# A change to a kernel

A Trainium2 kernel in raw Bass for eight cores. Each change is traced through the code before it is run; then its result is given, and at the end why.

## The inputs

From the reference program:

~~~python
kernel_name = 'mk_recurrent_d1_jaxref_2048_cbf732'
def setup_inputs(seed: int = 0):
    np.random.seed(seed)
    _w = jnp.asarray
    def _L0_attn_setup():
        import jax, jax.numpy as jnp
        import numpy as np
        D_MODEL = 2048
        NHEAD = 16
        LN_EPS = 1e-05
        key = jax.random.key(seed)
        ks = jax.random.split(key, 6)
        scale = 1.0 / np.sqrt(D_MODEL)
        return {'x': jax.random.normal(ks[0], (4, 4096, D_MODEL), dtype=jnp.float32), 'Wq': jax.random.normal(ks[1], (D_MODEL, D_MODEL), dtype=jnp.float32) * scale, 'Wv': jax.random.normal(ks[2], (D_MODEL, D_MODEL), dtype=jnp.float32) * scale, 'Wg': jax.random.normal(ks[3], (D_MODEL, D_MODEL), dtype=jnp.float32) * scale, 'Wo': jax.random.normal(ks[4], (D_MODEL, D_MODEL), dtype=jnp.float32) * scale, 'beta': jnp.full((NHEAD,), -0.2, dtype=jnp.float32), 'ln_g': jnp.ones((D_MODEL,), dtype=jnp.float32), 'ln_b': jnp.zeros((D_MODEL,), dtype=jnp.float32)}
    _L0_attn_in = _L0_attn_setup()
    def _L0_ffn_setup():
        import jax, jax.numpy as jnp
        import numpy as np
        DIM = 2048
        INNER = 4 * DIM
        EPS = 1e-05
        def simple_rms_norm(x):
            d = x.shape[-1]
            n = jnp.linalg.norm(x, axis=-1, keepdims=True)
            return x / jnp.maximum(n, 1e-12) * jnp.sqrt(jnp.asarray(d, x.dtype))
        def activation_quant(x):
            scale = 127.0 / jnp.clip(jnp.max(jnp.abs(x), axis=-1, keepdims=True), EPS)
            return jnp.clip(jnp.round(x * scale), -128, 127) / scale
        def weight_quant(w):
            scale = 1.0 / jnp.clip(jnp.mean(jnp.abs(w)), EPS)
            return jnp.clip(jnp.round(w * scale), -1, 1) / scale
        def ste(x, q):
            return x + jax.lax.stop_gradient(q - x)
        def bitlinear158(x, w):
            xn = simple_rms_norm(x)
            xq = ste(xn, activation_quant(xn))
            wq = ste(w, weight_quant(w))
            return jnp.einsum('bsi,oi->bso', xq, wq)
        key = jax.random.key(seed)
        k1, k2, k3 = jax.random.split(key, 3)
        x = jax.random.normal(k1, (4, 2048, DIM), dtype=jnp.float32)
        w1 = jax.random.normal(k2, (INNER, DIM), dtype=jnp.float32) * DIM ** (-0.5)
        w2 = jax.random.normal(k3, (DIM, INNER), dtype=jnp.float32) * INNER ** (-0.5)
        return {'x': x, 'w1': w1, 'w2': w2}
    _L0_ffn_in = _L0_ffn_setup()
    _d = {
        "L0_attn_x": _L0_attn_in["x"],
        "L0_attn_Wq": _L0_attn_in["Wq"],
        "L0_attn_Wv": _L0_attn_in["Wv"],
        "L0_attn_Wg": _L0_attn_in["Wg"],
        "L0_attn_Wo": _L0_attn_in["Wo"],
        "L0_attn_beta": _L0_attn_in["beta"],
        "L0_attn_ln_g": _L0_attn_in["ln_g"],
        "L0_attn_ln_b": _L0_attn_in["ln_b"],
        "L0_ffn_w1": _L0_ffn_in["w1"],
        "L0_ffn_w2": _L0_ffn_in["w2"],
    }
    _x0 = _d["L0_attn_x"]
    _d["L0_attn_x"] = jax.random.normal(jax.random.fold_in(jax.random.key(seed), 1), (2, 16384, 2048), dtype=_x0.dtype)
    del _x0
    return _d
~~~

## The kernel

This version passes the check below. Parts that the changes do not touch are left out, as marked.

~~~python
import numpy as np
import ml_dtypes
import concourse.bass as bass
import concourse.mybir as mybir
from concourse.bass_utils import run_bass_kernel_spmd
from contextlib import ExitStack
F32 = mybir.dt.float32
BF16 = mybir.dt.bfloat16
FP16 = mybir.dt.float16
FP8 = mybir.dt.float8e4
AF = mybir.ActivationFunctionType
ALU = mybir.AluOpType
AX = mybir.AxisListType
D = 2048
INNER = 8192
# ... lines 16 to 26 left out
Q, GV, GG, GO = 0, 1, 2, 3
NRING = 5
# ... lines 29 to 31 left out
NF1 = 61
TURN0 = [0, 1, 2, 3, 4, 5, 6, 7, 12, 13, 14, 15, 8, 9, 10, 11]
WG_OF = [3, 4, 6, 7, 5, 0, 1, 2]
P1, P2, P3, P4, P5, P6, P7 = 1, 2, 3, 4, 5, 6, 7
ORDER = (P1, P2, P6, P5, P7, P4, P3)
# ... lines 37 to 44 stand in the diff
    def up(self, *name, k=1):
        self.n += k
        if name:
            self.table[name] = self.n
        return k
    def mark(self, *name):
        self.table[name] = self.n
    def at(self, *name):
        return self.table.get(name, 1)
def share(total, s, steps=64):
    return range(total * s // steps, total * (s + 1) // steps)
def base_of(table, stage):
    return sum(table.get(k, 0) for k in STAGES[:STAGES.index(stage)])
def weight_tasks(hf, st, s):
    out = []
    for kind, table, unit0 in (("a", ABS1, 0), ("q", QUANT1, 0), ("a", ABS2, 64)):
        first, last = 0, 64
        if (hf, st) == (1, Q):
            first, last = (0, 30) if kind == "a" else (38, 64)
        elif (hf, st) == (1, GO) and kind == "a":
            first, last = 0, 44
        if first <= s < last:
            out += [(kind, unit0 + base_of(table, (hf, st)) + u) for u in share(table.get((hf, st), 0), s - first, last - first)]
# ... lines 68 to 70 left out
def steps(hf, st):
    if hf == 0 and st == Q:
        return q0_steps()
    if hf == 0 and st == GV:
        return [(c, 2 * hp + n) for hp in range(2) for c in range(16) for n in range(2)]
    return [(c, n) for c in range(16) for n in range(4)]
def pieces():
    out = []
    for hf, st in STAGES:
        out += [(hf, st, q) for q in range(32 if (hf, st) == (0, GV) else 16)]
    return out
PIECES = pieces()
RING = {p: r for r, p in enumerate(PIECES)}
def piece_at(hf, st, s):
    return RING[hf, st, s // 2 if (hf, st) == (0, GV) else s // 4]
def out_order(hf):
    if hf == 0:
        first = [(o, t) for t8 in (0, 8) for o in (0, 1) for t in range(t8, t8 + 8, 2)]
# ... lines 89 to 92 left out
def weight_slots():
    slot, before, held, nxt = [], [], {}, 0
    for r, (hf, st, q) in enumerate(PIECES):
# ... lines 96 to 115 left out
def _program(nc, tables):
    def dt(name, shape, dtyp, kind):
        return nc.dram_tensor(name, shape, dtyp, kind=kind).ap()
# ... lines 119 to 136 left out
    with ExitStack() as ctx:
        base = (nc.sbuf_base + 63) // 64 * 64
        spot = [0]
        def at(name, width, dtyp, off):
            return nc.alloc_sbuf_tensor_at(name, [128, width], dtyp, offset=base + off)
# ... lines 142 to 208 left out
        ones = small("ones", 128)
# ... lines 210 to 240 left out
        wcol = small("wcol", 8)
        assert OSM + spot[0] <= 212800, spot[0]
        ps = [ctx.enter_context(nc.psum_tensor(f"ps{i}", [128, 512], F32)) for i in range(8)]
        psb = [t.bitcast(BF16) for t in ps]
        psh = [t.bitcast(FP16) for t in ps]
        def tally(name):
            return Tally(ctx.enter_context(nc.semaphore(name)), tables.setdefault(name, {}))
        T = tally("t_done")
        V = tally("v_done")
# ... lines 250 to 286 left out
        tasks = {}
        order_bg = []
        for hf, st in STAGES:
            for s in range(64):
                for t in weight_tasks(hf, st, s):
# ... lines 292 to 300 stand in the diff
        def bg_free(b, g):
            if g >= 2:
                if order_bg[g - 2][0] == "a":
# ... lines 304 to 310 left out
        def place(blk, k, jj):
            return TURN0.index(jj) if (blk, k) == (0, 0) else 32 * blk + 16 * k + jj
        def units_of(piece):
            return [(QS[j % 2], QS[j % 2].at("u", j)) for j in (8 * piece + 6, 8 * piece + 7)]
        def sync(b):
# ... lines 316 to 328 left out
            def load_bg(g, unit):
# ... lines 330 to 332 left out
                elif g in (g_half1, g_half1 + 1):
                    b.wait_ge(T.sem, T.at("mm", 0, GO, 63))
                b.dma_start(out=bg[g % 2][:, :], in_=w12_d[unit]).then_inc(bg_loaded(g).sem, bg_loaded(g).up("bg", g, k=16))
            def load_pair(g):
                tb, p = divmod(g, 4)
                for k, i in enumerate(pair_tiles(g)):
                    if tb > 0:
                        b.wait_ge(T.sem, T.at("pfree", g - 4))
                    elif k == 0:
                        b.wait_ge(T.sem, T.at("mm", 1, GG, 63))
# ... lines 343 to 352 left out
            for s in range(1, 64, 2):
                k = s // 2 % 2
                b.wait_ge(S.sem, S.at("ev", 0, GG, s))
                b.dma_start(out=g_d[s // 4, :, 1024 * (s // 2 % 2):1024 * (s // 2 % 2) + 1024], in_=gst[k][:, :]
                            ).then_inc(GS[k].sem, GS[k].up("g", s, k=16))
            def load_gate(q):
                c, n = q % 16, q // 16
                if q >= 8:
                    b.wait_ge(V.sem, V.at("yg", 0, q - 8))
                if q == 0:
                    b.wait_ge(T.sem, T.at("pz", NPT // 4 - 1))
                    b.wait_ge(T.sem, T.at("ztr"))
                    for k in range(2):
# ... lines 366 to 371 stand in the diff
                        for g in range(4):
# ... lines 373 to 382 stand in the diff
                    for i in range(16, 32):
                        if i + 2 < 32:
                            load_x(i + 2)
                        store_xq(i)
            def load_w1(w):
# ... lines 388 to 393 left out
                elif w >= 4:
                    b.wait_ge(T.sem, T.at("mm", 1, GO, 63))
                elif w >= 2:
                    b.wait_ge(T.sem, T.at("blk", RING[1, GO, 8]))
# ... lines 398 to 403 left out
            for chunk in range(32):
                tb, ic = divmod(chunk, 8)
                while nw < 7 * chunk + 7:
# ... lines 407 to 414 left out
            def load_h(g):
# ... lines 416 to 418 left out
                if g < 2:
                    b.wait_ge(V.sem, V.at("bg", len(order_bg) - 2 + (len(order_bg) + g) % 2))
# ... lines 421 to 491 left out
        def pool(b):
            def load_w(r):
                hf, st, piece = PIECES[r]
                if wprev[r] is not None:
                    b.wait_ge(T.sem, T.at("blk", wprev[r]))
                elif r >= NRING and hf == 0:
                    b.wait_ge(S.sem, S.at("abs", 39))
                elif r >= NRING:
                    b.wait_ge(V.sem, V.at("yg", 1, 63))
                b.dma_start(out=wr[wslot[r]][:, :], in_=W_d[st][piece % 16]
                            ).then_inc(RG[wslot[r]].sem, RG[wslot[r]].up("w", r, k=16))
# ... lines 503 to 517 left out
            def store_units(*key):
                for g, kind, unit in tasks.get(key, ()):
                    if kind == "q":
                        store_unit(unit)
            def subtract_mean(q):
                c, n = q % 16, q // 16
                b.wait_ge(V.sem, V.at("ymean", 0, n))
                if q >= 2:
                    b.wait_ge(V.sem, V.at("nrm2", 0, q - 2))
                b.wait_ge(V.sem, V.at("yb", 0, c, n))
                b.tensor_tensor(nrm0[q % 2][:, :], y_at(c, n), tok(sumy, n), ALU.subtract).then_inc(G.sem, G.up("nrm1", 0, q))
            for r in range(NRING):
                load_w(r)
            for i in range(NPF):
                load_pref(i)
            nxt = NRING
            for blk in range(32):
                if blk >= 5:
                    for i in range(4 * (blk - 5) + NPF, min(NPT, 4 * (blk - 5) + NPF + 4)):
# ... lines 537 to 547 stand in the diff
                        b.tensor_tensor(tok(sumq, n), tok(sumq, n), sqt[s % 2][:, :], ALU.add
                                        ).then_inc(G.sem, G.up("sumq", hf, s))
                    if st != GO:
                        limit = r_now + NRING if s % (2 if (hf, st) == (0, GV) else 4) == 0 else 0
                    else:
                        limit = RING[hf, GO, 0] + {0: 9, 15 + 8 * (hf == 0): 13, 31: 16, 47: 19}.get(s, 0)
                    while nxt < min(len(PIECES), limit):
                        load_w(nxt)
                        nxt += 1
# ... lines 557 to 563 stand in the diff
            def load_bg(g, unit):
                bg_free(b, g)
                b.dma_start(out=bg[g % 2][:, :], in_=w12_d[unit]).then_inc(bg_loaded(g).sem, bg_loaded(g).up("bg", g, k=16))
# ... lines 567 to 574 left out
            for d in range(64):
                for g, kind, unit in tasks.get(("f1", d), ()):
                    load_bg(g, unit)
                if d > 0:
                    store_h(d - 1, 0)
                    store_h(d - 1, 1)
                    store_units("f1", d - 1)
# ... lines 582 to 608 left out
        def fin_place(f):
            seg, q = divmod(f, 8)
            blk, op = divmod(seg, 2)
            which, pr = divmod(q, 2)
# ... lines 613 to 615 left out
        def make_sums(b, own):
            def sums(g):
                p = g % 4
                if g >= 4:
                    b.wait_ge(T.sem, T.at("pfree", g - 4))
                for k in range(2):
                    b.wait_ge(TL[2 * p + k].sem, TL[2 * p + k].at("t", g))
                b.tensor_tensor(S1[p][:, :], T2[p][:, 0:1024], T2[p][:, 1024:2048], ALU.add).then_inc(V.sem, V.up("S1", g))
                own()
                b.tensor_tensor(S2[p][:, :], S1[p][:, :], T1[p][:, 0:1024], ALU.subtract).then_inc(V.sem, V.up("S2", g))
                b.tensor_tensor(T2[p][:, 0:1024], T1[p][:, 0:1024], T2[p][:, 0:1024], ALU.subtract).then_inc(V.sem, V.up("S3", g))
                own()
                b.tensor_tensor(S4[p][:, :], T1[p][:, 1024:2048], S2[p][:, :], ALU.subtract).then_inc(V.sem, V.up("S4", g))
            return sums
        def vector(b):
            def own():
                b.wait_ge(V.sem, V.n)
            sums = make_sums(b, own)
            b.memset(ones[:, :], 1.0).then_inc(V.sem, V.up())
            b.memset(cons[:, 0:1], LN_EPS).then_inc(V.sem, V.up())
            b.memset(cons[:, 1:2], MAGIC).then_inc(V.sem, V.up("init"))
            def x_tile(i):
# ... lines 638 to 653 left out
                b.tensor_scalar(aq[:, 0:1], col(AM, i), AMIN, 1.0 / 127.0, ALU.max, ALU.mult).then_inc(V.sem, V.up())
# ... lines 655 to 660 left out
                b.tensor_scalar(of(xqm, i)[:, :], x[:, :], aq[:, 1:2], OFF, ALU.mult, ALU.add).then_inc(V.sem, V.up("xqm", i))
            def x_scales():
# ... lines 663 to 668 left out
                b.scalar_tensor_tensor(n2, VX[:, :], float(D), n2, ALU.mult, ALU.mult).then_inc(V.sem, V.up())
# ... lines 670 to 674 left out
                b.scalar_tensor_tensor(E1[:, :], n2, 0.5, E1[:, :], ALU.mult, ALU.mult).then_inc(V.sem, V.up())
                own()
                b.scalar_tensor_tensor(nr, nr, 0.5, E1[:, :], ALU.mult, ALU.add).then_inc(V.sem, V.up())
# ... lines 678 to 681 left out
                b.tensor_tensor(E1[:, :], AM[:, :], RS[:, :], ALU.mult).then_inc(V.sem, V.up())
                own()
                b.scalar_tensor_tensor(E1[:, :], nr, SQD, E1[:, :], ALU.mult, ALU.mult).then_inc(V.sem, V.up())
                own()
                b.tensor_scalar(E1[:, :], E1[:, :], 1e-5, 1.0 / 127.0, ALU.max, ALU.mult).then_inc(V.sem, V.up())
            def pref_group(g):
# ... lines 688 to 699 left out
                b.tensor_scalar(pmv[p][:, 6:7], psx[p][:, 0:1], -1.0, None, ALU.mult).then_inc(V.sem, V.up())
# ... lines 701 to 706 left out
                for jj in range(4):
                    b.tensor_scalar(BASE[p][:, 16 * jj:16 * jj + 16], E4[:, 16 * jj:16 * jj + 16], prs[p][:, 4 + jj:5 + jj],
                                    None, ALU.mult).then_inc(V.sem, V.up("base", g))
                own()
                b.tensor_tensor(E4[:, :], E4[:, :], L4[:, :], ALU.mult).then_inc(V.sem, V.up())
# ... lines 712 to 717 left out
            b.tensor_scalar(expb[:, :], lnl[:, :], iota[:, 0:1], None, ALU.mult).then_inc(V.sem, V.up())
# ... lines 719 to 728 left out
            for k in range(4):
                own()
                b.reduce_sum(zsum[0:16, k:k + 1], ps[4 + k][0:16, :], AX.X).then_inc(V.sem, V.up())
# ... lines 732 to 734 left out
            b.tensor_scalar(zsum[0:16, 4:5], zsum[0:16, 4:5], 1.0 / D, None, ALU.mult).then_inc(V.sem, V.up())
            own()
            for k in range(4):
                b.tensor_scalar(zb[0:16, 512 * k:512 * k + 512], ps[4 + k][0:16, :], zsum[0:16, 4:5], None, ALU.subtract
                                ).then_inc(V.sem, V.up("zb"))
            b.wait_ge(T.sem, T.at("ztr"))
            b.tensor_copy(zT[:, :], ps[7][:, 0:256]).then_inc(V.sem, V.up("zT"))
            def unit(g, j):
# ... lines 743 to 760 left out
                b.tensor_tensor(qb[:, 2048:2560], qb[:, 1536:2048], qb[:, 2560:3072], ALU.subtract).then_inc(V.sem, V.up())
                own()
                b.tensor_tensor(w[:, 3072:3584], qb[:, 1024:1536], qb[:, 2048:2560], ALU.subtract, saturate=False
# ... lines 764 to 771 stand in the diff
                b.wait_ge(S.sem, S.at("abs", 64 * k + 63))
                own()
# ... lines 774 to 780 stand in the diff
            def mean_of(hf, n):
                b.wait_ge(T.sem, T.at("ysum", hf, n))
                if n == 0 or (hf == 0 and n == 2):
                    own()
                b.tensor_scalar(tok(sumy, n), ps[4 + n][:, :], 1.0 / D, None, ALU.mult).then_inc(V.sem, V.up("ymean", hf, n))
            def var_of(hf, n):
                b.wait_ge(T.sem, T.at("ymsq", hf, n))
                own()
                b.tensor_tensor(tok(sumq, n), tok(sumy, n), tok(sumy, n), ALU.mult).then_inc(V.sem, V.up())
                own()
                b.scalar_tensor_tensor(tok(sumq, n), ps[4 + n][:, :], 1.0 / D, tok(sumq, n),
                                       ALU.mult, ALU.subtract).then_inc(V.sem, V.up())
                own()
                b.tensor_scalar(tok(sumq, n), tok(sumq, n), 0.0, None, ALU.max).then_inc(V.sem, V.up("yvar", hf, n))
            def scan(hf, s, c, n):
                b.wait_ge(T.sem, T.at("mm", hf, GV, s))
                b.wait_ge(S.sem, S.at("ev", hf, GG if hf == 0 else Q, 63))
# ... lines 798 to 800 left out
                first = n == 0 or (hf == 0 and n == 2)
                own()
                b.tensor_tensor_scan(St[s % 2][:, :], lam[:, c:c + 1].broadcast_to([128, 512]), ps[s % 4][:, :],
                                     carry[:, c:c + 1] if first else St[(s - 1) % 2][:, 511:512],
                                     ALU.mult, ALU.add).then_inc(V.sem, V.up("scan", hf, s))
                own()
                b.tensor_tensor(y_at(c, n), St[s % 2][:, :], y_at(c, n), ALU.mult).then_inc(V.sem, V.up("y", hf, s))
# ... lines 808 to 810 left out
            def gated0(q):
                c, n = q % 16, q // 16
                b.wait_ge(G.sem, G.at("nrm1", 0, q))
                b.wait_ge(S.sem, S.at("yrs", 0, n // 2))
                b.scalar_tensor_tensor(nrm0[q % 2][:, :], nrm0[q % 2][:, :], lng[:, c:c + 1], tok(sumq, n),
                                       ALU.mult, ALU.mult).then_inc(V.sem, V.up())
                b.wait_ge(GL[q % 8].sem, GL[q % 8].at("g", q))
                own()
                b.scalar_tensor_tensor(y_at(c, n), nrm0[q % 2][:, :], lnb[:, c:c + 1], gl[q % 8][:, :],
                                       ALU.add, ALU.mult).then_inc(V.sem, V.up("yg", 0, q))
# ... lines 821 to 826 stand in the diff
                    own()
                    b.tensor_copy(carry[:, c:c + 1], ps[6][:, c:c + 1]).then_inc(V.sem, V.up("carry", c))
                scan(0, s, c, n)
                if s == 34:
                    mean_of(0, 0)
                    mean_of(0, 1)
# ... lines 833 to 847 stand in the diff
            x_scales()
            weight_mean(0)
            own()
            b.tensor_scalar(E1[:, :], E1[:, :], wcol[:, 2:3], None, ALU.mult).then_inc(V.sem, V.up("e1"))
            for s in range(64):
                units((1, Q, s))
            for s, (c, n) in enumerate(steps(1, GV)):
                scan(1, s, c, n)
                units((1, GV, s))
            for n in range(4):
                mean_of(1, n)
            for n in range(4):
                var_of(1, n)
            b.wait_ge(S.sem, S.at("yrs", 1))
            def gated(s):
                c1, n1 = divmod(s, 4)
                b.wait_ge(S.sem, S.at("ev", 1, GG, s))
                b.wait_ge(V.sem, V.at("nrm2", 1, s))
                b.scalar_tensor_tensor(y_at(c1, n1), nrmt[s % 2][:, :], lnb[:, c1:c1 + 1], gate[s % 4][:, :],
                                       ALU.add, ALU.mult).then_inc(V.sem, V.up("yg", 1, s))
                if c1 == 15:
                    V.mark("ygn", 1, n1)
            for s, (c, n) in enumerate(steps(1, GG)):
# ... lines 871 to 876 left out
                b.scalar_tensor_tensor(nrmt[s % 2][:, :], nrmt[s % 2][:, :], lng[:, c:c + 1], tok(sumq, n),
                                       ALU.mult, ALU.mult).then_inc(V.sem, V.up("nrm2", 1, s))
                units((1, GG, s))
            gated(63)
            for s in range(64):
                if s == 48:
# ... lines 883 to 889 stand in the diff
                for k, t in enumerate(pair_tiles(4 * tb + p)):
                    b.wait_ge(S.sem, S.at("h", d, pr, k))
                    b.reduce_max(col(HM, 8 * t + ic), h[i][:, 1024 * k:1024 * k + 1024], AX.X, apply_absolute_value=True
                                 ).then_inc(V.sem, V.up("hmx", d, pr, k))
            def c11(d, pr):
# ... lines 895 to 898 left out
                b.tensor_tensor(u[2 * (d % 2) + pr][:, 0:512], ps[6 + pr][:, :], m1s[pr][:, :], ALU.add
                                ).then_inc(V.sem, V.up("c11", d, pr))
# ... lines 901 to 911 left out
            def scales_of_h(part):
# ... lines 913 to 918 left out
                b.scalar_tensor_tensor(e, n2, 0.5, e, ALU.mult, ALU.mult).then_inc(V.sem, V.up())
                own()
                b.scalar_tensor_tensor(nr, nr, 0.5, e, ALU.mult, ALU.add).then_inc(V.sem, V.up())
# ... lines 922 to 926 left out
                b.scalar_tensor_tensor(mx, nr, SQI, mx, ALU.mult, ALU.mult).then_inc(V.sem, V.up())
# ... lines 928 to 931 left out
                b.tensor_scalar(e, mx, 1.0 / 127.0, wcol[:, 3:4], ALU.mult, ALU.mult).then_inc(V.sem, V.up())
                own()
                b.scalar_tensor_tensor(AH[:, lo:hi], nr, 127.0 * SQI, n2, ALU.mult, ALU.mult).then_inc(V.sem, V.up("ah", part))
                own()
            def quantise(blk, q):
# ... lines 937 to 941 left out
                b.tensor_scalar(hq[i][:, :], hs[i][:, :], col(AH, t), OFF, ALU.mult, ALU.add
                                ).then_inc(V.sem, V.up("hq", g))
            def turned(blk, k, jj):
                pr, kt = jj // 8, 8 * (jj % 8)
                tc = place(blk, k, jj)
                b.wait_ge(T.sem, T.at("ht", tc))
                dst = (R1, R2)[k][pr]
                b.tensor_scalar(dst[:, 128 * kt:128 * kt + 1024], psh[6 + tc % 2][:, :], -OFF, None, ALU.add
                                ).then_inc(V.sem, V.up("he", tc))
            for pr in range(2):
                c11(0, pr)
            for d in range(64):
                for pr in range(2):
                    b.wait_ge(T.sem, T.at(P6, d, pr))
                    b.tensor_copy(u2s[2 * (d % 2) + pr][:, :], ps[2 * (d % 2) + pr][:, :]).then_inc(V.sem, V.up("u2s", d, pr))
                if d > 0:
                    add_max(d - 1, 0)
                for pr in range(2):
                    b.wait_ge(T.sem, T.at(P7, d, pr))
                    b.tensor_copy(u3s[pr][:, :], ps[2 * (d % 2) + pr][:, :]).then_inc(V.sem, V.up("u3s", d, pr))
                for pr in range(2):
                    b.wait_ge(V.sem, V.at("u3s", d, pr))
                    b.tensor_tensor(u[2 * (d % 2) + pr][:, 1536:2048], ps[4 + pr][:, :], u3s[pr][:, :], ALU.add
# ... lines 965 to 974 stand in the diff
                if d == 63:
                    for jj in TURN0[:12]:
                        turned(0, 0, jj)
                    quantise(0, 4)
                    quantise(0, 5)
                for pr in range(2):
# ... lines 981 to 986 stand in the diff
                    scales_of_h(0)
# ... lines 988 to 1001 stand in the diff
                turned(0, 1, jj)
            add_max(63, 1)
            norms_of_h(1)
            quantise(0, 7)
            for jj in range(4, 8):
                turned(0, 1, jj)
# ... lines 1008 to 1018 left out
            def finish(f):
# ... lines 1020 to 1022 left out
                b.tensor_tensor(cb[q][:, :], cb[q][:, :], sin[i][:, :], ALU.mult).then_inc(V.sem, V.up("fm", f))
# ... lines 1024 to 1029 left out
            for seg in range(16):
# ... lines 1031 to 1045 left out
                for pr in range(2):
# ... lines 1047 to 1049 left out
                    b.tensor_tensor(cb[pr][:, :], ps[2 + pr][:, :], n1s[pr][:, :], ALU.add).then_inc(V.sem, V.up("c11", "d", seg, pr))
# ... lines 1051 to 1077 left out
        def scalar(b):
# ... lines 1079 to 1136 left out
            def evac(hf, st, s, c, n, bank):
                b.wait_ge(T.sem, T.at("mm", hf, st, s))
                if st == Q:
                    if hf == 1 and s == 0:
                        b.wait_ge(T.sem, T.at("mm", 0, GO, 63))
# ... lines 1142 to 1146 left out
                    b.activation(y_at(c, n), ps[bank][:, :], AF.Copy).then_inc(S.sem, S.up("ev", hf, st, s))
                elif st == GG and hf == 0:
# ... lines 1149 to 1151 left out
                    b.activation(gst[k][:, 512 * (s % 2):512 * (s % 2) + 512], ps[bank][:, :], AF.Silu
                                 ).then_inc(S.sem, S.up("ev", hf, st, s))
                elif st == GG:
# ... lines 1155 to 1158 left out
                    b.activation(gate[s % 4][:, :], ps[bank][:, :], AF.Silu).then_inc(S.sem, S.up("ev", hf, st, s))
                else:
# ... lines 1161 to 1164 left out
                    b.activation(sst[s % 4][:, :], ps[bank][:, :], AF.Copy).then_inc(S.sem, S.up("ev", hf, st, s))
                    o, t0 = out_order(hf)[s // 2]
                    i = 16 * hf + t0 + s % 2
# ... lines 1168 to 1175 stand in the diff
                                     ).then_inc(S.sem, S.up("abs", j))
                    else:
                        b.wait_ge(V.sem, V.at("wmean", j // 64))
                        b.activation(bg[g % 2][:, :], bg[g % 2][:, :], AF.Identity, bias=magic,
                                     scale=wcol[:, 4 + j // 64:5 + j // 64]).then_inc(S.sem, S.up())
                    S.mark("bg", g)
            order = q0_steps()
            for j in range(22):
# ... lines 1184 to 1195 left out
                if j >= 6:
                    evac(0, Q, j - 6, order[j - 6][0], order[j - 6][1], j % 2)
            for slot in range(16, 128):
# ... lines 1199 to 1203 left out
                if slot < 64:
                    evac(0, Q, slot, order[slot][0], order[slot][1], slot % 4)
                else:
                    evac(0, GG, slot - 64, 0, 0, slot % 4)
            def square(hf, s, c, n):
                b.wait_ge(V.sem, V.at("y", hf, s))
                if s >= 2 and hf == 0 and steps(0, GV)[s - 2][0] > 0:
# ... lines 1211 to 1258 left out
            for s, (c, n) in enumerate(steps(1, GG)):
# ... lines 1260 to 1263 left out
                weights((1, GG, s))
            for s in range(64):
                evac(1, GO, s, 0, 0, OB[s // 2 % 4][s % 2])
                weights((1, GO, s))
            def m1(d, pr):
                b.wait_ge(T.sem, T.at(P1, d, pr))
                if d > 0:
                    b.wait_ge(V.sem, V.at("c11", d - 1, pr))
                b.activation(m1s[pr][:, :], ps[2 * (d % 2) + pr][:, :], AF.Copy).then_inc(S.sem, S.up("m1s", d, pr))
# ... lines 1273 to 1296 left out
            for d in range(64):
                if d == 51:
# ... lines 1299 to 1305 stand in the diff
                    v = u[2 * (d % 2) + pr]
                    b.wait_ge(V.sem, V.at("c22", d, pr))
# ... lines 1308 to 1311 left out
                for pr in range(2):
                    v = u[2 * (d % 2) + pr]
# ... lines 1314 to 1319 stand in the diff
                    b.activation(v[:, 0:1024], v[:, 0:1024], AF.Gelu, scale=e1_of(d, pr, 0)).then_inc(S.sem, S.up("g", d, pr))
            second(63, 0)
# ... lines 1322 to 1328 left out
            def turned(blk, k, jj):
                pr, kt = jj // 8, 8 * (jj % 8)
                tc = 32 * blk + 16 * k + jj
                b.wait_ge(T.sem, T.at("ht", tc))
                dst = (R1, R2)[k][pr]
                b.activation(dst[:, 128 * kt:128 * kt + 1024], psh[6 + tc % 2][:, :], AF.Copy, bias=-OFF
                             ).then_inc(S.sem, S.up("he", tc))
            for seg in range(16):
                blk, op = divmod(seg, 2)
                if op == 0 and blk > 0:
                    for jj in range(8, 16):
                        turned(blk, 1, jj)
                for pr in range(2):
# ... lines 1342 to 1344 left out
                    b.activation(n1s[pr][:, :], ps[pr][:, :], AF.Copy).then_inc(S.sem, S.up("n1s", seg, pr))
                if seg == 0:
                    sqrt_of(1)
                for pr in range(2):
                    b.wait_ge(V.sem, V.at("c11", "d", seg, pr))
                    silu(8 * seg + pr, cb[pr])
                if op == 1 and blk < 7:
                    for jj in range(8):
                        turned(blk + 1, 0, jj)
                for pr in range(2):
# ... lines 1355 to 1357 left out
                    b.activation(n2s[pr][:, :], ps[pr][:, :], AF.Copy).then_inc(S.sem, S.up("n2s", seg, pr))
# ... lines 1359 to 1361 left out
                for pr in range(2):
                    b.wait_ge(T.sem, T.at(P7, "d", seg, pr))
                    b.wait_ge(V.sem, V.at("c11", "d", seg, pr))
                    b.activation(n1s[pr][:, :], ps[pr][:, :], AF.Copy).then_inc(S.sem, S.up("n3s", seg, pr))
# ... lines 1366 to 1377 left out
        def tensor(b):
# ... lines 1379 to 1431 left out
            def sum_squares(hf, n):
                b.wait_ge(V.sem, V.at("ymean", hf, n))
                b.wait_ge(G.sem, G.at("sumq", hf, {0: {0: 30, 1: 31, 2: 62, 3: 63}, 1: {0: 60, 1: 61, 2: 62, 3: 63}}[hf][n]))
                b.matmul(ps[4 + n][:, :], ones[:, :], tok(sumq, n), start=True, stop=True).then_inc(T.sem, T.up("ymsq", hf, n))
            order = q0_steps()
            for j in range(21):
# ... lines 1438 to 1441 left out
                if j >= 5:
                    s = j - 5
                    if s >= 2:
                        b.wait_ge(S.sem, S.at("ev", 0, Q, s - 2))
                    b.wait_ge(S.sem, S.at("xne", s - s % 4 + 3, 1))
                    project(0, Q, s, order[s][0], order[s][1], s % 2)
            for slot in range(16, 128):
                if slot < 20:
                    b.wait_ge(S.sem, S.at("ev", 0, Q, 14 + slot % 2))
                elif slot < 68:
                    b.wait_ge(S.sem, S.at("ev", 0, Q, slot - 4))
                else:
                    b.wait_ge(S.sem, S.at("ev", 0, GG, slot - 68))
# ... lines 1455 to 1468 left out
            for s, (c, n) in enumerate(steps(0, GV)):
# ... lines 1470 to 1472 left out
                else:
                    b.wait_ge(S.sem, S.at("ev", 0, GG, 60 + s))
# ... lines 1475 to 1490 left out
            def output_pair(hf, P):
# ... lines 1492 to 1494 left out
                if P >= len(sets):
                    b.wait_ge(S.sem, S.at("ev", hf, GO, 2 * (P - len(sets)) + 1))
                elif hf == 0:
                    b.wait_ge(V.sem, V.at("scan", 0, 63))
                else:
                    b.wait_ge(S.sem, S.at("ev", 1, GG, 63))
                if o == 0 or (hf == 0 and P < 16):
                    b.wait_ge(V.sem, V.at("ygn", hf, t0 // 4))
                for dg in range(4):
                    r = RING[hf, GO, 4 * o + dg]
                    b.wait_ge(RG[wslot[r]].sem, RG[wslot[r]].at("w", r))
                    for pr in range(2):
# ... lines 1507 to 1511 left out
                        if dg == 3:
                            mm.then_inc(T.sem, T.up("mm", hf, GO, 2 * P + pr))
# ... lines 1514 to 1529 left out
            for s, (c, n) in enumerate(steps(1, Q)):
                if s >= 6:
                    b.wait_ge(S.sem, S.at("ev", 1, Q, s - 6))
                else:
                    b.wait_ge(S.sem, S.at("ev", 0, GO, 63))
                b.wait_ge(S.sem, S.at("xne", 31, 1))
                project(1, Q, s, c, n, s % 6)
                if s == 36:
                    b.wait_ge(S.sem, S.at("xqe", 31, 1))
                    b.wait_ge(V.sem, V.at("wtot", 0))
                    b.matmul(ps[6][:, 0:1], ones[:, :], wcol[:, 0:1], start=True, stop=True
                             ).then_inc(T.sem, T.up("wtot", 0))
            for s, (c, n) in enumerate(steps(1, GV)):
                if s >= 4:
                    b.wait_ge(V.sem, V.at("scan", 1, s - 4))
                else:
                    b.wait_ge(S.sem, S.at("ev", 1, Q, 60 + s))
# ... lines 1547 to 1549 left out
            for s, (c, n) in enumerate(steps(1, GG)):
                if s >= 4:
                    b.wait_ge(S.sem, S.at("ev", 1, GG, s - 4))
                else:
                    b.wait_ge(V.sem, V.at("scan", 1, 60 + s))
                project(1, GG, s, c, n, s % 4)
# ... lines 1556 to 1566 left out
            def burst(k, d):
# ... lines 1568 to 1571 left out
                for pr in range(2):
# ... lines 1573 to 1575 left out
                    if k == P1:
# ... lines 1577 to 1579 left out
                        else:
                            b.wait_ge(S.sem, S.at("ev", 1, GO, 63))
                        b.wait_ge(TL[2 * p].sem, TL[2 * p].at("t", g))
                    elif k == P2:
# ... lines 1584 to 1589 stand in the diff
                        b.wait_ge(V.sem, V.at("S2", g))
                    elif k == P5:
# ... lines 1592 to 1599 stand in the diff
                        b.wait_ge(V.sem, V.at("u2s", d, pr))
                        b.wait_ge(V.sem, V.at("S3", g))
                    elif k == P4:
# ... lines 1603 to 1608 left out
                    for kt in range(8):
                        mm = b.matmul(ps[bank][:, :], operand(k, p, kt), wf[w % NW1][:, 512 * kt:512 * kt + 512],
# ... lines 1611 to 1613 left out
                    if k == P3 and ic == 7:
                        T.mark("pfree", g)
                if d % 2 == 1:
# ... lines 1617 to 1624 stand in the diff
                b.wait_ge(V.sem, V.at("hq", g))
                if tc < 2:
                    b.wait_ge(V.sem, V.at("c11", 63, tc))
# ... lines 1628 to 1635 left out
            for d in range(64):
                burst(P6, d)
                burst(P5, d)
# ... lines 1639 to 1644 stand in the diff
                        turn_h(0, 0, jj)
                burst(P4, d)
                if d == 63:
                    for jj in TURN0[8:12]:
# ... lines 1649 to 1653 left out
            for jj in TURN0[12:]:
                turn_h(0, 0, jj)
            for seg in range(16):
                blk, op = divmod(seg, 2)
                for k in ORDER:
                    for kp in range(4):
# ... lines 1660 to 1662 left out
                        for pr in range(2):
                            bank = {P1: 0, P6: 0, P7: 0, P4: 0, P2: 2, P5: 4, P3: 4}[k] + pr
                            if kp == 0:
# ... lines 1666 to 1675 left out
                                elif k == P2:
                                    if seg > 0:
                                        b.wait_ge(V.sem, V.at("c11", "d", seg - 1, pr))
# ... lines 1679 to 1762 left out
        in_maps.append(dict(shared, xr=xc, xpref=pref))
# ... lines 1764 to 1773 left out
~~~

## The check

Each version is built for the chip and then run in the instruction-level simulator with its race detector on. The run must end, and the outputs must be finite and agree with the reference within bounds. A version can fail by a data race, a semaphore race, a deadlock, NaN or inf, wrong values, a read of memory that it has not written, or a refusal by the build. The simulator fills memory that was never written with NaN and refuses most reads of bytes that still belong to an earlier tile. The race detector takes semaphore waits and drains, with what follows from them, as order. Queue order serves between TensorE's matmuls and transposes, except in the row-tile case below; on another engine it does not order a compute instruction's write after an earlier compute instruction's read, whatever the distance. It also counts as data races, when nothing orders them, two engines on one PSUM bank and 32-partition quadrant, reads included; two matmuls from different row tiles of one tiling mode into one bank and quadrant; and two Pool instructions in which different Q7 cores both read or both write the same 16 partitions, the cores being counted from each operand's start partition. A wait on an engine's compute instruction covers its earlier compute instructions. Most reads of SBUF or PSUM bytes last written under another tensor's name are refused, padding included.

## Change 1, to the kernel above

~~~diff
--- before.py
+++ after.py
@@ -37,8 +37,9 @@
 SLOT = {P1: 0, P2: 1, P3: 2, P6: 3, P5: 4, P7: 5, P4: 6}
 STAGES = ((0, Q), (0, GG), (0, GV), (0, GO), (1, Q), (1, GV), (1, GG), (1, GO))
 ABS1 = {(0, GV): 40, (1, Q): 24}
-QUANT1 = {(1, Q): 14, (1, GV): 8, (1, GG): 6, (1, GO): 36}
-ABS2 = {(1, GV): 26, (1, GG): 26, (1, GO): 12}
+QUANT1 = {(1, Q): 16, (1, GV): 8, (1, GG): 8, (1, GO): 32}
+ABS2 = {(1, GV): 24, (1, GG): 24}
+NABS2F, DQ = 16, 8
 class Tally:
     def __init__(self, sem, table):
         self.sem, self.n, self.table = sem, 0, table
@@ -292,9 +293,10 @@
                     tasks.setdefault((hf, st, s), []).append((len(order_bg),) + t)
                     order_bg.append(t)
         for d in range(64):
-            for j in share(64, d, NF1) if d < NF1 else ():
-                tasks.setdefault(("f1", d), []).append((len(order_bg), "q", 64 + j))
-                order_bg.append(("q", 64 + j))
+            for t in ([("a", 128 - NABS2F + j) for j in share(NABS2F, d, DQ)] if d < DQ
+                      else [("q", 64 + j) for j in share(64, d - DQ, NF1 - DQ)] if d < NF1 else ()):
+                tasks.setdefault(("f1", d), []).append((len(order_bg),) + t)
+                order_bg.append(t)
         g_half1 = min(t[0][0] for k, t in tasks.items() if k[0] == 1)
         def bg_loaded(g):
             return (BG if g < tasks[("f1", 0)][0][0] else BF)[g % 2]
@@ -366,6 +368,7 @@
                         b.wait_ge(GS[k].sem, GS[k].at("g", 61 + 2 * k))
                 b.dma_start(out=gl[q % 8][:, :], in_=g_d[c, :, 512 * n:512 * n + 512]
                             ).then_inc(GL[q % 8].sem, GL[q % 8].up("g", q, k=16))
+            blocks = iter(range(64))
             for hf, st in STAGES:
                 for s in range(64):
                     if (hf, st, s) == (1, GO, 8):
@@ -373,10 +376,10 @@
                             load_pair(g)
                     for g, kind, unit in tasks.get((hf, st, s), ()):
                         load_bg(g, unit)
-                    if (hf, st) == (0, GV) and s >= 32:
-                        load_gate(s - 32)
+                    if (hf, st) == (0, GV) and (32 <= s < 40 or s >= 40 and s % 4 < 3):
+                        load_gate(next(blocks))
                 if (hf, st) == (0, GV):
-                    for q in range(32, 64):
+                    for q in blocks:
                         load_gate(q)
                     load_x(16)
                     load_x(17)
@@ -537,11 +540,12 @@
                         load_pref(i)
                 load_w(nxt)
                 nxt += 1
+            blocks = iter(range(64))
             for hf, st in STAGES[2:]:
                 for s, (c, n) in enumerate(steps(hf, st)):
                     r_now = piece_at(hf, st, s)
-                    if (hf, st) == (0, GV) and s >= 37:
-                        subtract_mean(s - 37)
+                    if (hf, st) == (0, GV) and s >= 37 and (s - 37) % 4 < 3:
+                        subtract_mean(next(blocks))
                     if st == GV and c > 0:
                         b.wait_ge(S.sem, S.at("ysq", hf, s))
                         b.wait_ge(G.sem, G.n)
@@ -557,7 +561,11 @@
                     if hf == 1 and s > 0:
                         store_units(hf, st, s - 1)
                 if (hf, st) == (0, GV):
-                    for q in range(27, 64):
+                    for q in blocks:
+                        if q == 30:
+                            while nxt < RING[0, GO, 9]:
+                                load_w(nxt)
+                                nxt += 1
                         subtract_mean(q)
                 if hf == 1:
                     store_units(hf, st, 63)
@@ -764,8 +772,8 @@
                                 ).then_inc(V.sem, V.up())
                 b.tensor_scalar(w[:, 0:2048], qb[:, 512:2560], -1.0, None, ALU.add, saturate=False).then_inc(V.sem, V.up())
                 b.tensor_copy(w[:, 2048:2560], qb[:, 2560:3072], saturate=False).then_inc(V.sem, V.up("unit", j))
-            def units(key):
-                for g, kind, j in tasks.get(key, ()):
+            def units(key, which=slice(None)):
+                for g, kind, j in tasks.get(key, ())[which]:
                     if kind == "q":
                         unit(g, j)
             def weight_mean(k):
@@ -774,7 +782,7 @@
                 b.reduce_sum(wcol[:, k:k + 1], absw[:, 64 * k:64 * k + 64], AX.X).then_inc(V.sem, V.up("wtot", k))
                 b.wait_ge(T.sem, T.at("wtot", k))
                 own()
-                b.tensor_scalar(wcol[:, 2 + k:3 + k], ps[6 - 2 * k][:, 0:1], 1.0 / (INNER * D), 1e-5, ALU.mult, ALU.max
+                b.tensor_scalar(wcol[:, 2 + k:3 + k], ps[6 + k][:, 0:1], 1.0 / (INNER * D), 1e-5, ALU.mult, ALU.max
                                 ).then_inc(V.sem, V.up())
                 own()
                 b.reciprocal(wcol[:, 4 + k:5 + k], wcol[:, 2 + k:3 + k]).then_inc(V.sem, V.up("wmean", k))
@@ -821,6 +829,7 @@
                 V.mark("nrm2", 0, q)
                 if c == 15:
                     V.mark("ygn", 0, n)
+            blocks = iter(range(64))
             for s, (c, n) in enumerate(steps(0, GV)):
                 if n == 0:
                     b.wait_ge(T.sem, T.at("carry", c))
@@ -833,15 +842,14 @@
                 elif s == 36:
                     var_of(0, 0)
                     var_of(0, 1)
-                elif s >= 38:
-                    gated0(s - 38)
+                elif s >= 38 and (s - 38) % 4 < 3:
+                    gated0(next(blocks))
             mean_of(0, 2)
             mean_of(0, 3)
-            for q in range(26, 32):
-                gated0(q)
-            var_of(0, 2)
-            var_of(0, 3)
-            for q in range(32, 64):
+            for q in blocks:
+                if q == 32:
+                    var_of(0, 2)
+                    var_of(0, 3)
                 gated0(q)
             for i in range(16, 32):
                 x_tile(i)
@@ -883,7 +891,6 @@
                     for p in range(4):
                         sums(p)
                 units((1, GO, s))
-            weight_mean(1)
             def add_max(d, pr):
                 tb, ic, p = d // 16, (d // 2) % 8, 2 * (d % 2) + pr
                 i = (2 * d + pr) % 3
@@ -965,10 +972,17 @@
                                     ).then_inc(V.sem, V.up("c22", d, pr))
                 if d > 0:
                     add_max(d - 1, 1)
+                if d + 1 == DQ:
+                    weight_mean(1)
+                first = 4 * ((d + 1) // 16) + 2 * ((d + 1) % 2)
+                if 15 <= d < 63 and d % 16 in (15, 0):
+                    sums(first)
                 if d < 63:
                     for pr in range(2):
                         c11(d + 1, pr)
-                units(("f1", d))
+                if 15 <= d < 63 and d % 16 in (15, 0):
+                    sums(first + 1)
+                units(("f1", d), slice(0, 1))
                 if d == 62:
                     quantise(0, 0)
                     quantise(0, 1)
@@ -981,6 +995,7 @@
                     b.wait_ge(T.sem, T.at(P3, d, pr))
                     b.tensor_tensor(u[2 * (d % 2) + pr][:, 512:1024], ps[4 + pr][:, :], u2s[2 * (d % 2) + pr][:, :], ALU.add
                                     ).then_inc(V.sem, V.up("c12", d, pr))
+                units(("f1", d), slice(1, 2))
                 if d == 50:
                     norms_of_h(0)
                 if d == 52:
@@ -988,14 +1003,6 @@
                 if d == 62:
                     quantise(0, 3)
                     quantise(0, 2)
-                if d % 16 == 14 and d < 63:
-                    sums(4 * (d // 16 + 1))
-                    sums(4 * (d // 16 + 1) + 1)
-                if d % 16 == 15 and d < 63:
-                    sums(4 * (d // 16 + 1) + 2)
-                    sums(4 * (d // 16 + 1) + 3)
-            for jj in TURN0[12:]:
-                turned(0, 0, jj)
             add_max(63, 0)
             quantise(0, 6)
             for jj in range(4):
@@ -1168,8 +1175,8 @@
                     b.wait_ge(S.sem, S.at("ev", hf, st, s))
                     b.dma_start(out=s_d[128 * i:128 * i + 128, 512 * o:512 * o + 512], in_=sst[s % 4][:, :]
                                 ).then_inc(SS[s % 4].sem, SS[s % 4].up("s", hf, s, k=16))
-            def weights(key):
-                for g, kind, j in tasks.get(key, ()):
+            def weights(key, which=slice(None)):
+                for g, kind, j in tasks.get(key, ())[which]:
                     b.wait_ge(bg_loaded(g).sem, bg_loaded(g).at("bg", g))
                     if kind == "a":
                         b.activation(bg[g % 2][:, :], bg[g % 2][:, :], AF.Abs, accum_out=absw[:, j:j + 1]
@@ -1299,7 +1306,7 @@
                     sqrt_of(0)
                 if d > 0:
                     second(d - 1, 0)
-                weights(("f1", d))
+                weights(("f1", d), slice(0, 2 if d < DQ else 1))
                 if d > 0:
                     second(d - 1, 1)
                 for pr in range(2):
@@ -1314,6 +1321,8 @@
                     b.wait_ge(T.sem, T.at(P4, d, pr))
                     b.activation(v[:, 1024:1536], ps[2 * (d % 2) + pr][:, :], AF.Gelu, scale=e1_of(d, pr, 1)
                                  ).then_inc(S.sem, S.up("c21", d, pr))
+                if d >= DQ:
+                    weights(("f1", d), slice(1, 2))
                 for pr in range(2):
                     v = u[2 * (d % 2) + pr]
                     b.wait_ge(V.sem, V.at("c12", d, pr))
@@ -1584,6 +1593,8 @@
                         bank = 6 + pr
                         if d > 0:
                             b.wait_ge(V.sem, V.at("c11", d - 1, pr))
+                        if (d, pr) == (DQ, 1):
+                            b.wait_ge(V.sem, V.at("wmean", 1))
                     elif k == P6:
                         bank = x
                         b.wait_ge(S.sem, S.at("m1s", d, pr))
@@ -1592,8 +1603,6 @@
                         bank = 4 + pr
                         if d > 0:
                             b.wait_ge(V.sem, V.at("c12", d - 1, pr))
-                        else:
-                            b.wait_ge(V.sem, V.at("wmean", 1))
                         b.wait_ge(V.sem, V.at("S1", g))
                     elif k == P7:
                         bank = x
@@ -1617,8 +1626,6 @@
                     T.mark("wfree", w)
             burst(P1, 0)
             burst(P2, 0)
-            b.wait_ge(V.sem, V.at("wtot", 1))
-            b.matmul(ps[4][:, 0:1], ones[:, :], wcol[:, 1:2], start=True, stop=True).then_inc(T.sem, T.up("wtot", 1))
             def turn_h(blk, k, jj):
                 tc = place(blk, k, jj)
                 g = 8 * blk + 4 * k + jj // 4
@@ -1639,6 +1646,10 @@
                 burst(P7, d)
                 if d < 63:
                     burst(P1, d + 1)
+                    if d + 1 == DQ:
+                        b.wait_ge(V.sem, V.at("c11", d, 1))
+                        b.wait_ge(V.sem, V.at("wtot", 1))
+                        b.matmul(ps[7][:, 0:1], ones[:, :], wcol[:, 1:2], start=True, stop=True).then_inc(T.sem, T.up("wtot", 1))
                     burst(P2, d + 1)
                 else:
                     for jj in TURN0[:8]:
~~~

### Trace

1. Hunks in order.
   - Task tables: `QUANT1` is redistributed, `ABS2` is cut to 48, and `NABS2F, DQ = 16, 8` is added.
   - `tasks[("f1", d)]`: "a" units 112..127 for d < 8, then "q" units.
   - Sync `load_gate`, Pool `subtract_mean` and Vector `gated0` are thinned to three in four steps. Pool also gets an early `load_w` at q == 30.
   - `units` and `weights` take a slice.
   - `weight_mean(1)` reads `ps[7]` instead of `ps[4]` and moves into the d loop. Its matmul moves to before `burst(P2, 8)`.
   - `sums` moves to d%16 in (15, 0), around `c11`.
   - Vector's block `for jj in TURN0[12:]: turned(0, 0, jj)` is deleted along with the old `sums`.

2. Counts. `QUANT1` is 16+8+8+32 = 64. `ABS1` is 64. `ABS2` is 24+24 = 48, plus 16 in f1 makes 64. `share(16, d, 8)` gives two units per d, with `128 - 16 + j` running 112..127. The "q" units take `share(64, d-8, 53)`, one or two per d, ending at d = 60. The first f1 index is 64+64+48 = 176, even as 192 was, so `bg[g % 2]` parity holds.

3. Slices. For d < 8 Scalar runs `slice(0, 2)`, both "a" units, and Vector's `units` skips "a". For d >= 8 Scalar runs `0:1` and `1:2`, and Vector runs the same two. No unit is lost or repeated.

4. Does `load_gate` stall? q 0..7 go out at s = 32..39. q = 8 goes at s = 40 and needs `yg` 0, which Vector issues at s = 38. q = 25 goes at s = 62 and needs `yg` 17, which Vector issues at s = 60. Each wait points at an earlier Vector step, and the remaining q follow after the loop.

5. Does Pool's order hold? `subtract_mean` runs at s = 37..39, 41..43 and so on, one step ahead of `gated0` at 38..40, 42..44. At q the wait `nrm2 q-2` names an earlier `gated0`. Vector's `var_of(0, 2)` at q == 32 follows `mean_of(0, 2)` and needs `ymsq`, which rests on sums of squares from the GV loop. At q == 30 Pool loads up to `RING[0, GO, 9]`, the limit formerly used at GO s = 0. The first output pairs use o in (0, 1), eight pieces held together. The slot rule is in lines left out, but nothing printed makes this wait on a block that needs q = 30.

6. Is `weight_mean(1)` a cycle? At d = 7 Vector waits for `abs` 127, which Scalar produces at d = 7 before `second(6, 1)`. Vector's preceding `add_max(6, 1)` rests on `second(6, 1)`, so Scalar has already passed. Tensor, after `burst(P1, 8)`, waits `c11(7, 1)` (issued by Vector at d = 6) and `wtot`, then writes `ps[7]`. Vector reads `ps[6 + k]` = `ps[7]` and raises `wmean`. P2 at (8, 1) waits for it before overwriting `ps[7]`, and P2 at (8, 0) uses `ps[6]`. `c11(8)` stands after `weight_mean`, so there is no loop. Scalar's first "q" of the second half is at d = 8 and waits `wmean` 1. Outside `weight_mean`, the first use of `wcol[:, 3:4]` comes with `scales_of_h`, far later.

7. Does putting `sums(first + 1)` after `c11(d + 1, 1)` deadlock? At d = 15, first = 4. Vector does `sums(4)`, `c11(16, 0)`, `c11(16, 1)`, `sums(5)`. `c11` needs P1 and P2. In `burst`, the P2 arm waits only on `c11` and now `wmean`. The printed wait on `S2` follows `bank = x` and the `m1s` wait, so it belongs to P6. P1 waits on the `TL` load. So P2(16, 1) does not need `S2` of 5, and P6(16, 1) gets it before Vector turns to `u2s(16)`. At d = 16, first = 6, and `sums(6)`, `sums(7)` wait `pfree` 2 and 3, set by P3 at d = 15. They serve d = 17. At d = 47 and 48 the indices are 12, 13 and 14, 15. d = 0 and d = 63 are excluded. That suspicion fails.

8. Deleted turns. `TURN0[12:]` is [8, 9, 10, 11]. Tensor still runs `for jj in TURN0[12:]: turn_h(0, 0, jj)`, which fills `psh[6 + tc % 2]` for tc = `TURN0.index(jj)` = 12..15. Vector's remaining calls for block 0, k = 0 are `for jj in TURN0[:12]` at d == 63. Does another engine take the four? Scalar's `turned` uses `tc = 32 * blk + 16 * k + jj` without `place`. Its printed calls are (blk, 1, 8..15) for blk > 0 and (blk + 1, 0, 0..7). The diff adds no call, and the unprinted lines are the same ones that stood beside Vector's call in the passing version.

9. What was lost? For jj = 8..11, `pr, kt = jj // 8, 8 * (jj % 8)` gives pr = 1 and kt = 0, 8, 16, 24. The missing writes are `R1[1]` columns 0..1023, 1024..2047, 2048..3071 and 3072..4095: half of the 64 tiles of 128 columns that `R1[1]` takes from eight calls. jj = 12..15 (tc 8..11) write the other half.

10. Does a wait then hang? Names "he" 12..15 are no longer raised. `at` is `self.table.get(name, 1)`, so a wait on a missing name asks for value 1, long since reached. Tensor does not block; it transposes 14 over 12 and 16 over 14 in bank 6, and 15 over 13 and 17 over 15 in bank 7, with no reader of 12..15 to collide with. This removes the deadlock and leaves no opposing engine for a PSUM race at those four.

11. Who reads the bytes? `R1` and `R2` are the turned h operands of the down projection. Segment 0 multiplies with `R1[1]` for its second row pair. Block 1's turns come after that block. The first read of those 4096 columns therefore meets bytes no instruction has written under the name `R1[1]`: either never written, or left by an earlier buffer at that offset. The allocation lines are left out, but both cases are refused reads. Finite wrong output would need the bytes to carry the right name.

12. Weighing. The thinned pacing, the moved mean and the moved `sums` close. The dropped `turned(0, 0, 8..11)` is met on every schedule, at the start of the down projection. The forecast is a refused read of unwritten or foreign bytes in `R1[1]`. NaN is the nearest alternative report.

Verdict before the run: it reads memory that it has not written, or goes out of bounds (chance of passing: 4 in 100).

### Result

The version read memory that it had not written, or went out of bounds.

~~~text
RuntimeError: Attempt to read data for sbuf tensor R1_1_171 (id: 134) accessed memory that's potentially conflicting with
  - wf0_139 (line 142, 
~~~

## Trying a fix

Steps 8 to 11 found this fault: R1_1_171 (id 134) is `R1[1]`, missing its turns for `TURN0[12:]`. wf0_139, with line 142, is the earlier tensor's entry, where the message is cut. A repair must restore Vector's four turns before `add_max(63, 0)`.

~~~diff
--- before.py
+++ after.py
@@ -1004,4 +1004,6 @@
                     quantise(0, 3)
                     quantise(0, 2)
+            for jj in TURN0[12:]:
+                turned(0, 0, jj)
             add_max(63, 0)
             quantise(0, 6)
~~~

The two lines put back the writes of columns 0..4095 of `R1[1]` and the "he" names 12..15, in the order of the passing version, so the refused read should end. They add no buffer and meet the four `turn_h` calls that Tensor still makes. The remaining risk is a fault hidden behind this one, in the moved sums, the mean in `ps[7]` or the early `load_w`; the trace closed each of them, partly through left-out lines. Chance of passing: 88 in 100.

The patched version passed the check.

The run confirms that the two restored lines end the refused read and that no second fault stood behind it in the simulator; the patched version was not run on a chip. The patch cures the fault and gives up nothing of the change except the deletion. "must restore Vector's four turns before `add_max(63, 0)`" is too strong: the copies are needed, but no printed line ties them to a place before `add_max(63, 0)`.

## Why change 1 failed

The rule is the check's: most reads of SBUF or PSUM bytes last written under another tensor's name are refused, and this read was one of them. Before the change Vector's copies out of PSUM put those bytes under the name `R1[1]` ahead of the down projection. By the code's logic a chip would be harmed too: half of block 0's `R1[1]` turn would be stale bytes (not run).

The trace in hindsight. The forecast of the trace was right, and steps 8 and 9 decided it.

One clause of step 11 is false: "Block 1's turns come after that block". Scalar's `if op == 1 and blk < 7:` issues `turned(blk + 1, 0, jj)` for jj 0 to 7 inside block 0's second segment. Those calls come after segment 0 and write `R1[0]`, so the step's conclusion about `R1[1]` stands.

Step 11 left open whether the bytes were "either never written, or left by an earlier buffer at that offset"; the message settles the second. Step 5 on the early `load_w` rested on left-out slot lines, step 8 partly on unprinted Scalar lines, and step 11 on unprinted allocations and operands. The patched version keeps the rest of the change, so the suspicions about `weight_mean(1)` and the moved `sums` did not make that version fail.

To carry over. When a change removes calls, match each one with its producer and its later reader. Where a missing wait name defaults to 1, a lost copy need not show as a hang: it can show as a read of foreign or unwritten bytes, or as wrong values where the old bytes carry the right name.
